# A change to a kernel

A Trainium2 kernel in raw Bass. Each change is traced through the code before it is run; then its result is given, and at the end why.

## The inputs

From the reference program:

~~~python
kernel_name = 'mk_decoder_postln_d1_seqx_r2_098e56'
~~~

The reference program's inputs, by name, type and shape:

~~~text
x: float32 [4, 1024, 512]
ctx_1024: float32 [4, 1024, 512]
mask_BxSxS2_ik1: int32 [4, 1024, 1024]
L0_attn_Wa: float32 [512, 16]
L0_attn_ba: float32 [16]
L0_attn_We: float32 [512, 16]
L0_attn_be: float32 [16]
L0_attn_Wi: float32 [512, 512]
L0_attn_Wo: float32 [512, 512]
L0_attn_Wv: float32 [512, 512]
L0_attn_Wout: float32 [512, 512]
L0_attn_chi: float32 [16]
L0_attn_beta_p: float32 [16]
L0_attn_iv_p: float32 [16]
L0_attn_ov_p: float32 [16]
L0_xattn_Wq: float32 [512, 512]
L0_xattn_bq: float32 [512]
L0_xattn_Wk: float32 [512, 512]
L0_xattn_bk: float32 [512]
L0_xattn_Wv: float32 [512, 512]
L0_xattn_bv: float32 [512]
L0_xattn_Wo: float32 [512, 512]
L0_xattn_bo: float32 [512]
L0_ffn_sim_matrix: float32 [512, 16]
L0_ffn_gates: float32 [16]
L0_ffn_q_proj: float32 [16, 512, 64]
L0_ffn_k_proj: float32 [16, 512, 64]
L0_ffn_v_proj: float32 [16, 512, 64]
L0_ffn_o_proj: float32 [16, 64, 512]
~~~

## The kernel

This version passes the check below. Parts that the changes do not touch are left out, as marked.

~~~python
import math
from contextlib import ExitStack
import concourse.bass as bass
from concourse import mybir
P = 128
B, S, D, H = 4, 1024, 512, 16
DH = D // H
KT = D // P
TT = S // P
CH = 512
NC_ = S // CH
HALF = TT // NC_
PAIRS = H // 2
EPS = 1e-5
SCALE = DH ** -0.5
MASKED = -57344.0 * 16384.0
ABSENT = -1e8
STACK_DMAS = 6
SLOTS = 3
PRING = 4
ALU = mybir.AluOpType
ACT = mybir.ActivationFunctionType
AX = mybir.AxisListType
# ... lines 24 to 28 left out
SLOT = (0, 1, 2, 0, 1, 2, 1, 0)
HALF_KINDS = ("Q", "K", "EX", "AP", "V", "CS", "st", "out", "xt", "xpad")
WIDE_KINDS = ("sm", "mneg", "sel", "RZ", "wpad")
CHUNKS = {"xk": KT, "wv": 2, "wk": 2, "wq": 2, "wo": 2}
MAXIMA = ((2, 3, 3, 3, 3, 3, 2, 2),) + ((2,) * 8,) * 4 + ((2, 3, 3, 3, 3, 3, 1, 0), (2, 2, 2, 2, 1, 0, 0, 0), (0,) * 8)
DIRECT = ((0, 1, 2, 7), (3, 4, 7), (3, 7), (3, 4, 7), (3, 7), (3, 4, 7), (3, 4, 7), tuple(range(TT)))
def block_parts(masked, p, kt):
    if not masked:
        return (0, 1)
    parts = (0, 1) if kt in DIRECT[p] else (0,)
    return parts + ((2,) if kt == TT - 1 and len(DIRECT[p]) < TT else ())
def pair_steps(masked, nxt):
    units = lambda p: [("sm", p, h, t) for h in range(2) for t in range(TT)]
    ahead = [m for p in range(1, 6) for m in units(p)] + units(7)[:7] + units(6) + units(7)[7:]
    norm_at = {n: (n,) for n in range(5)} if masked else {4: (0,)}
    steps = []
# ... lines 45 to 104 left out
def section_steps(masked, att, nxt):
    steps = []
    first = [("sm", 0, h, t) for h in range(2) for t in range(TT)]
    def with_maxima(units, rates):
        out = []
        for unit, rate in zip(units, rates):
            out.extend(unit)
            out.extend(first[:rate])
            del first[:rate]
        return out
# ... lines 115 to 143 left out
                steps += [("mask", TT + t)] + ([("mload", TT + t + 2)] if t < TT - 2 else [])
            steps += tail[t]
        steps += [("load", "wk", 0), ("load", "wk", 1)]
    else:
        steps += [step for some in tail for step in some]
    if att:
        if masked:
            steps.append(("bo",))
        steps += [("ct", t) for t in range(4)]
        for t in range(TT):
            if nxt and t < 2:
                steps += [("split", "wk", t), ("load", "wq", t)]
            steps.append(("out", t))
            if t + 4 < TT:
                steps.append(("ct", t + 4))
    elif nxt:
        for k in range(2):
            steps += [("split", "wk", k), ("load", "wq", k)]
    after = [("root",), ("ln", 0), ("ln", 1)] if att else []
    if nxt:
        store = [("store",)] if att else []
# ... lines 165 to 204 left out
class Section:
    def __init__(self, number, i, att, nxt, steps):
        self.number, self.i, self.att, self.nxt, self.steps = number, i, att, nxt, steps
        one = lambda b: bass.ds(b, 1)
        if number == 0:
            self.next_batch = one(0)
        elif number == 1:
            self.batch, self.next_batch = one(i), one(i + 1)
        else:
            self.batch = one(B - 1)
class Count:
    def __init__(self, lists, test):
        self.at = [{s: n for n, s in enumerate(s for s in steps if test(s))} for steps in lists]
        self.first, self.body = len(self.at[0]), len(self.at[1])
    def before(self, sec):
        if sec.number == 0:
            return 0
        if sec.number == 1:
            return sec.i * self.body + self.first
        return self.first + (B - 1) * self.body
    def upto(self, sec, step):
        n = self.at[sec.number][step] + 1
        if sec.number == 0:
            return n
        if sec.number == 1:
            return sec.i * self.body + self.first + n
        return self.first + (B - 1) * self.body + n
class Ring:
    def __init__(self, lists, kinds, size=2):
        self.size = size
        self.count = Count(lists, lambda s: s[0] in kinds)
        assert self.count.body % size == 0
    def place(self, sec, step):
        c, size = self.count, self.size
        n = c.at[sec.number][step]
        if sec.number == 0:
            return n % size, n // size
        if sec.number == 1:
            return (c.first + n) % size, sec.i * (c.body // size) + (c.first + n) // size
        n += c.first + (B - 1) * c.body
        return n % size, n // size
def attention(nc, masked, io):
    lists = [section_steps(masked, False, True), section_steps(masked, True, True), section_steps(masked, True, False)]
# ... lines 248 to 253 left out
        def __init__(self, test):
            self.at = [{s[1:]: n for n, s in enumerate(s for s in steps if test(s))}
                       for steps in numbered]
            self.first, self.body = len(self.at[0]), len(self.at[1])
# ... lines 258 to 281 left out
    gates = kind_count("EX")
    ctx = ExitStack()
    with ctx:
# ... lines 285 to 287 left out
        ctx.enter_context(nc.sbuf_tensor(f"arena{int(masked)}", [P, size], mybir.dt.uint8))
        start = -(-base // 64) * 64
        wide = {F32: 4, F32R: 4, BF16: 2, FP8: 1, I32: 4}
        def sb(name, shape, dt=F32, at=None):
            n = wide[dt]
            for k in shape[1:]:
                n *= k
            if at is None:
                at = start + used[0]
                used[0] += -(-n // 64) * 64
                assert used[0] + 64 <= size, (name, used[0], size)
            t = nc.alloc_sbuf_tensor_at(f"{name}_{int(masked)}", shape, dt, offset=at)
            place[name] = at
            return t
        place = {}
        sem = lambda n: ctx.enter_context(nc.semaphore(f"{n}_{int(masked)}"))
# ... lines 304 to 315 left out
        first = sb("first", [P, 4, S], F32R) if masked else qk
# ... lines 317 to 320 left out
        eye = sb("eye", [P, P])
# ... lines 322 to 339 left out
            bo = sb("bo", [P, D])
# ... lines 341 to 346 left out
        else:
# ... lines 348 to 355 left out
            over_dram = nc.dram_tensor("over_aperture", [B, H, S], F32).ap()
# ... lines 357 to 362 left out
        psum = lambda n, shape: ctx.enter_context(nc.psum_tensor(f"{n}_{int(masked)}", shape, F32))
# ... lines 364 to 366 left out
        const_in = sem("const_in")
# ... lines 368 to 373 left out
        stage_full = [sem(f"stage_full{b}") for b in range(2)]
# ... lines 375 to 416 left out
        CONSTS = 6 if masked else 7
        def chunk_parts(what, k):
            if what == "xk":
                return x_hi[:, k, :], x_lo[:, k, :]
            w = wkv if what in ("wv", "wk") else w0
            half = lambda part: w[:, part, 2 * k:2 * k + 2, :].rearrange("p k n -> p (k n)")
            return half(0), half(1)
        def alone(eng):
            eng.sem_inc(apart, 1)
        def wide_unit(eng, sec, step):
            b, n = wide_ring.place(sec, step)
            eng.wait_ge(wide_full[b], n + 1)
            return wides[b], wide_free[b]
        def half_unit(eng, sec, step):
            b, n = half_ring.place(sec, step)
            eng.wait_ge(half_full[b], n + 1)
            return halfs[b], half_free[b]
        def half_emptied(eng, sec, step):
            b, n = half_ring.place(sec, step)
            eng.wait_ge(half_free[b], n + 1)
        def pair_stacked(eng, sec, p, h, earlier=False):
            s = SLOT[p]
            n = stacks[s].before(sec) if earlier else stacks[s].upto(sec, ("stack", p))
            eng.wait_ge(stacked[s][h], n * (STACK_DMAS // 2 * 16))
        def row_landed(eng, sec, p, now):
            s = SLOT[p]
            eng.wait_ge(mrow_in[s], (rows[s].upto(sec, ("mneg", p)) if now else rows[s].before(sec)) * 16)
        def stage_landed(eng, sec, what, k):
            n = loads.upto(sec, ("load", what, k))
            b = (loads.at[sec.number]["load", what, k]) % 2
            eng.wait_ge(stage_full[b], (n + 1 - b) * 8 if sec.number != 1 else
                        sec.i * (loads.body * 8) + (loads.first + loads.at[1]["load", what, k] + 2 - b) // 2 * 16)
            return stage[:, b, :]
        block = ctx.enter_context(nc.Block(f"layer{int(masked)}"))
        @block.sync
        def _(sp):
            for t, src in ((eye, io["eye"]), (neg_eye, io["neg_eye"])):
                sp.dma_start(t[:, :], src).then_inc(const_in, 16)
            if masked:
                sp.dma_start(bq[:, :], io["bq"].rearrange("(g p) -> p g", p=P),
# ... lines 457 to 596 left out
            def split(raw, hi, lo):
                pool.tensor_scalar(hi, raw, 1.0, 0.0, ALU.mult, ALU.add)
                pool.drain()
                return pool.tensor_tensor(lo, raw, hi.bitcast(F32), ALU.subtract)
# ... lines 601 to 722 left out
            def parts(out, hi_l, lo_l, hi_r, lo_r):
                for k in range(KT):
                    for n, (a, b) in enumerate(((hi_l, hi_r), (hi_l, lo_r), (lo_l, hi_r))):
                        last = pe.matmul(out, a(k), b(k), start=(k == 0 and n == 0), stop=(k == KT - 1 and n == 2))
                return last
            def ones_rounds(p):
                return [(p, kt, part) for kt in range(TT) for part in block_parts(masked, p, kt) if part > 0]
            def chunks_ready(sec, what):
                done = ("split", what, CHUNKS[what] - 1)
                if fast(sec.number, what):
                    pe.wait_ge(lo_ready, los.upto(sec, done))
                else:
                    pe.wait_ge(pool_split, pool_splits.upto(sec, done))
# ... lines 736 to 879 left out
        def _(act):
            act.wait_ge(const_in, 16 * CONSTS)
            def run(sec):
                for step in sec.steps:
# ... lines 884 to 1018 left out
                    elif kind == "xt":
# ... lines 1020 to 1022 left out
                        act.activation(xts[c][:, :, t % HALF * P:(t % HALF + 1) * P],
                                       bank[:, :].rearrange("p (k n) -> p k n", k=KT), ACT.Copy).then_inc(free, 1)
                        if t % HALF == HALF - 1:
                            act.drain().then_inc(xt_ready, 1)
# ... lines 1027 to 1046 left out
        def _(dve):
            dve.memset(acc[:, :, :], 0.0)
            dve.sem_inc(stored, 1)
            dve.wait_ge(const_in, 16 * CONSTS)
            if masked:
                dve.memset(ones[:, :], 1.0)
# ... lines 1053 to 1090 left out
            def layer_norm(tiles):
                for q in tiles:
                    dve.tensor_scalar(y[:, q, :], y[:, q, :], mv[:, q, 0:1], rstd[:, q:q + 1],
                                      ALU.subtract, ALU.mult).then_inc(x_ready, 1)
            def turn_weights(n):
                if n == 0:
# ... lines 1097 to 1125 left out
            def run(sec):
                for step in sec.steps:
                    kind = step[0]
                    if kind in ("K", "Q") and step[1] == 0:
# ... lines 1130 to 1136 left out
                        if masked:
                            dve.scalar_tensor_tensor(out=first[:, at + 1, part], in0=bank[:, :],
                                                     scalar=(bq if kind == "Q" else bk)[:, 0:1],
                                                     in1=first[:, at, part].bitcast(F32), op0=ALU.add,
                                                     op1=ALU.subtract).then_inc(free, 1)
                        else:
                            dve.tensor_tensor(first[:, at + 1, part], bank[:, :], first[:, at, part].bitcast(F32),
                                              ALU.subtract).then_inc(free, 1)
                        dve.drain().then_inc(lo_ready, 1)
                    elif kind == "xs":
# ... lines 1147 to 1164 left out
                    elif kind == "mask":
# ... lines 1166 to 1173 left out
                        dve.tensor_scalar(mask[:, t, :], mstage[:, n % 2, :], 0, fill,
                                          ALU.is_equal, ALU.mult, saturate=False).then_inc(mstage_free, 1)
                    elif kind == "V":
                        t = step[1]
# ... lines 1178 to 1186 left out
                    elif kind == "EX":
# ... lines 1188 to 1192 left out
                        if c == 0 and sec.att:
                            dve.wait_ge(over_sent, sections.before(sec) * 16)
                            alone(dve)
                        dve.wait_ge(gate_exp, gates.upto(sec, step))
                        alone(dve)
                        over = over_gate[:, c * CH:(c + 1) * CH]
# ... lines 1199 to 1297 left out
                            root(sec, 1, ("root",))
                        layer_norm(range(HALF + 2 * n, HALF + 2 * n + 2))
            run(Section(0, None, False, True, lists[0]))
            with dve.Fori(0, B - 1) as i:
                run(Section(1, i, True, True, lists[1]))
            run(Section(2, None, True, False, lists[2]))
WS, WK = 2, 2
E = 16
HD = 64
WIDE = E * HD
FK = WIDE // P
RING = 8
INV = HD ** -0.5
BANK_KINDS = ("lg", "p", "turn", "out", "score", "prob_t", "pv", "mixed_t", "pad")
def key_halves(t):
    return range(1 if t < HALF else NC_)
def token_slot(g, tile):
    two, one, now, nxt, after = (tile(n) for n in range(g - 2, g + 3))
    keys = key_halves(one[1]) if one else ()
    order = [
        ("load", after), ("split", nxt), ("square", nxt),
        ("p", now, 0), ("turn", one), ("out", two), ("p", now, 1),
        *[("score", one, c) for c in keys],
        ("norm_root", nxt), ("var_root", two), ("p", now, 2), ("ln", two), ("p", now, 3),
        *[("prob_t", one, c) for c in keys],
        ("lg", nxt), ("p", now, 4), ("pv", one), ("store", two), ("p", now, 5), ("mixed_t", one, 0), ("mixed_t", one, 1),
        ("route", nxt),
    ]
    return [step for step in order if step[1]]
def token_sections():
    opening = lambda n: (1, n) if n >= 0 else None
    inner = lambda n: (n // TT, n % TT)
    closing = lambda n: (0, n) if n < TT else None
    first = [("load", (1, 0)), ("w", 0), ("w", 1), ("load", (1, 1)), ("split", (1, 0)), ("square", (1, 0)),
             ("lg", (1, 0)), ("norm_root", (1, 0)), ("route", (1, 0))]
    for step in token_slot(0, opening) + token_slot(1, opening):
        if step[0] == "p" and step[1] == (1, 0) and step[2]:
            first += [("w", 2 * step[2]), ("w", 2 * step[2] + 1)]
        if step[0] == "p" and step[1] == (1, 1) and step[2] < 4:
            first.append(("w", 12 + step[2]))
        first.append(step)
    body = [step for g in range(2, TT + 2) for step in token_slot(g, inner)]
    body += [("pad", n) for n in range(-sum(step[0] in BANK_KINDS for step in body) % RING)]
    return first, body, [step for g in range(2, TT + 2) for step in token_slot(g, closing)]
def expert_layer(nc, io):
    lists = [list(steps) for steps in token_sections()]
    ring = Ring(lists, BANK_KINDS, RING)
    ctx = ExitStack()
    with ctx:
# ... lines 1347 to 1349 left out
        ctx.enter_context(nc.sbuf_tensor("arena_e", [P, size], mybir.dt.uint8))
        def sb(name, shape, dt=F32):
            n = 4
            for k in shape[1:]:
                n *= k
            at = start + used[0]
            used[0] += -(-n // 64) * 64
            assert used[0] + 64 <= size, (name, used[0], size)
            return nc.alloc_sbuf_tensor_at(f"{name}_e", shape, dt, offset=at)
        sem = lambda n: ctx.enter_context(nc.semaphore(f"{n}_e"))
        w_in = sb("w_in", [P, 6, 2, KT, CH], F32R)
        w_out = sb("w_out", [P, 2, FK, D], F32R)
        w_stage = sb("w_stage", [P, WS, WK, CH])
        x_raw = sb("x_raw", [P, 2, KT, P])
        x = sb("x", [P, 2, 2, KT, P], F32R)
        y = sb("y", [P, TT, D])
        weighted = sb("weighted", [P, 2, 2 * CH])
        qk = sb("qk", [P, 2, 2, HD])
        v = sb("v", [P, TT, HD])
# ... lines 1369 to 1373 left out
        mixed_t = sb("mixed_t", [P, 2, FK, P], F32R)
        eye = sb("eye", [P, P])
        causal = sb("causal", [P, P])
        lower = sb("lower", [P, E, E])
        beats = sb("beats", [P, E, E])
        sim_raw = sb("sim_raw", [P, KT, E])
        sim_sq = sb("sim_sq", [P, KT, E])
        sim = sb("sim", [P, 2, KT, E], F32R)
        ones = sb("ones", [P, P])
        norm = sb("norm", [P, 4, E])
        gates = sb("gates", [P, E])
        lg = sb("lg", [P, E])
        pick = sb("pick", [P, E])
        rw = sb("rw", [P, TT, E])
        small = sb("small", [P, 8])
        sums = sb("sums", [P, TT])
        root = sb("root", [P, TT])
        junk = sb("junk", [P, D])
        nmax = sb("nmax", [P, 2, 2])
# ... lines 1393 to 1395 left out
        mv = sb("mv", [P, TT, 2])
        sd = sb("sd", [P, TT])
        rstd = sb("rstd", [P, TT])
        tmp = sb("tmp", [P, TT])
        bank_of = [ctx.enter_context(nc.psum_tensor(f"work{b}_e", [P, CH], F32)) for b in range(RING)]
        const_in = sem("const_in")
        setup = sem("setup")
        apart = sem("apart")
        norm_sem = sem("norm_sem")
        work_full = [sem(f"work_full{b}") for b in range(RING)]
        work_free = [sem(f"work_free{b}") for b in range(RING)]
        stage_full = [sem(f"stage_full{b}") for b in range(WS)]
        stage_free = sem("stage_free")
        w_hi = sem("w_hi")
        w_ready = sem("w_ready")
        x_in = [sem(f"x_in{b}") for b in range(2)]
        y_in = [sem(f"y_in{b}") for b in range(2)]
        x_hi = sem("x_hi")
        x_ready = sem("x_ready")
        squared = sem("squared")
# ... lines 1416 to 1428 left out
        var_ready = sem("var_ready")
        rstd_ready = sem("rstd_ready")
        y_ready = sem("y_ready")
        stored = sem("stored")
        w_chunks = [w_in[:, w, :, k:k + WK, :] for w in range(6) for k in range(0, KT, WK)]
        w_chunks += [w_out[:, :, k:k + WK, :] for k in range(0, FK, WK)]
        keys = lambda t, c: min(CH, (t + 1) * P - c * CH)
        scored = lambda t: sum(len(key_halves(q)) for q in range(t))
        def token_tile(sec, tile):
            if sec.number == 0:
                return tile[1]
            if sec.number == 1:
                return sec.i * TT + (tile[0] * TT + tile[1])
            return (B - 1) * TT + tile[1]
        def score_no(sec, tile, c):
            n = scored(tile[1]) + c
            if sec.number == 0:
                return n
            if sec.number == 1:
                return sec.i * scored(TT) + (tile[0] * scored(TT) + n)
            return (B - 1) * scored(TT) + n
        def full(eng, sec, step):
            b, n = ring.place(sec, step)
            eng.wait_ge(work_full[b], n + 1)
            return bank_of[b], work_free[b]
        def alone(eng):
            eng.sem_inc(apart, 1)
        block = ctx.enter_context(nc.Block("experts"))
        @block.sync
        def _(sp):
            for t, src in ((eye, io["eye"]), (causal, io["causal"])):
                sp.dma_start(t[:, :], src).then_inc(const_in, 16)
            sp.dma_start(sim_raw[:, :, :], io["sim"].rearrange("(k p) e -> p k e", p=P)).then_inc(const_in, 16)
            sp.dma_start(gates[:, :], io["gates"].partition_broadcast(P)).then_inc(const_in, 16)
            sp.dma_start(lower[:, :, :], io["lower"].partition_broadcast(P)).then_inc(const_in, 16)
            def run(sec):
                for step in sec.steps:
                    kind = step[0]
                    if kind == "load":
                        tile = step[1]
                        t = tile[1]
                        n = token_tile(sec, tile)
                        batch = sec.next_batch if tile[0] else sec.batch
                        if sec.number or t >= 2:
                            sp.wait_ge(x_ready, n - 1)
                            alone(sp)
                        if sec.number:
                            sp.wait_ge(stored, n * 16 - (4 * 16 - 1))
                            alone(sp)
                        sp.dma_start(x_raw[:, t % 2, :, :], io["src_t"][batch, :, t * P:(t + 1) * P]
                                     .rearrange("b (k p) s -> p (b k) s", p=P)).then_inc(x_in[t % 2], 16)
                        sp.dma_start(y[:, t, :], io["res"][batch, t * P:(t + 1) * P, :]
                                     .rearrange("b p d -> (b p) d")).then_inc(y_in[t % 2], 16)
                    elif kind == "w":
                        n = step[1]
                        if n >= WS:
                            sp.wait_ge(stage_free, n - WS + 1)
                        w, k = n // (KT // WK), n % (KT // WK) * WK
                        if w < 6:
                            src = io[("wq", "wk", "wv")[w // 2]][k * P:(k + WK) * P, (w % 2) * CH:(w % 2 + 1) * CH]
                        else:
                            k = (n - 6 * KT // WK) * WK
                            src = io["wo"][k * P:(k + WK) * P, :]
                        sp.dma_start(w_stage[:, n % WS, :, :], src.rearrange("(k p) n -> p k n", p=P))\
                          .then_inc(stage_full[n % WS], 16)
                    elif kind == "store":
                        t = step[1][1]
                        sp.wait_ge(y_ready, token_tile(sec, step[1]) + 1)
                        alone(sp)
                        sp.dma_start(io["out"][sec.batch, t * P:(t + 1) * P, :].rearrange("b p d -> (b p) d"), y[:, t, :])\
                          .then_inc(stored, 16)
            run(Section(0, None, False, True, lists[0]))
            with sp.Fori(0, B - 1) as i:
                run(Section(1, i, True, True, lists[1]))
            run(Section(2, None, True, False, lists[2]))
            sp.wait_ge(stored, 1 + B * TT * 16)
        @block.gpsimd
        def _(pool):
            pool.sem_inc(stored, 1)
            def run(sec):
                for step in sec.steps:
                    kind = step[0]
                    if kind == "split":
                        b = step[1][1] % 2
                        pool.wait_ge(x_hi, token_tile(sec, step[1]) + 1)
                        alone(pool)
                        pool.tensor_tensor(x[:, b, 1, :, :], x_raw[:, b, :, :], x[:, b, 0, :, :].bitcast(F32), ALU.subtract)
                        pool.drain().then_inc(x_ready, 1)
                    elif kind == "p" and step[2] % 2:
                        _, tile, w = step
                        t = tile[1]
                        pool.wait_ge(weighted_in, token_tile(sec, tile) * 3 + (w // 2 + 1))
                        alone(pool)
                        buf = weighted[:, (3 * t + w // 2) % 2, :]
                        for n in (CH, CH // 2, CH // 4):
                            pool.tensor_tensor(buf[:, 0:n], buf[:, 0:n], buf[:, n:2 * n], ALU.add)
                            pool.drain()
                        dst = qk[:, t % 2, w // 2, :] if w < 4 else v[:, t, :]
                        pool.tensor_tensor(dst, buf[:, 0:HD], buf[:, HD:2 * HD], ALU.add)
                        pool.drain().then_inc(summed, 1)
                    elif kind == "ln":
                        t = step[1][1]
                        pool.wait_ge(rstd_ready, token_tile(sec, step[1]) + 1)
                        alone(pool)
                        pool.tensor_scalar(y[:, t, :], y[:, t, :], mv[:, t, 0:1], rstd[:, t:t + 1],
                                           ALU.subtract, ALU.mult)
                        pool.drain().then_inc(y_ready, 1)
            run(Section(0, None, False, True, lists[0]))
            with pool.Fori(0, B - 1) as i:
                run(Section(1, i, True, True, lists[1]))
            run(Section(2, None, True, False, lists[2]))
        @block.tensor
        def _(pe):
            pe.wait_ge(setup, 1)
            pe.wait_ge(norm_sem, 1)
            for k in range(KT):
                last = pe.matmul(bank_of[0][:, 0:E], ones[:, :], sim_sq[:, k, :], start=(k == 0), stop=(k == KT - 1))
            last.then_inc(norm_sem, 1)
            pe.wait_ge(norm_sem, 5)
            def parts(out, hi_l, lo_l, hi_r, lo_r, tiles=KT):
                for k in range(tiles):
                    for n, (a, b) in enumerate(((hi_l, hi_r), (hi_l, lo_r), (lo_l, hi_r))):
                        last = pe.matmul(out, a(k), b(k), start=(k == 0 and n == 0),
                                         stop=(k == tiles - 1 and n == 2))
                return last
            def run(sec):
                for step in sec.steps:
# ... lines 1556 to 1570 left out
                    elif kind == "p":
                        w = step[2]
                        if sec.number == 0 and t == 0:
                            pe.wait_ge(w_ready, (w + 1) * KT // WK)
                        last = parts(bank[:, :], lambda k: x[:, t % 2, 0, k, :], lambda k: x[:, t % 2, 1, k, :],
                                     lambda k: w_in[:, w, 0, k, :], lambda k: w_in[:, w, 1, k, :])
# ... lines 1577 to 1586 left out
                    elif kind == "prob_t":
                        c = step[2]
                        pe.wait_ge(prob_ready, score_no(sec, tile, c) + 1)
                        for j in range(keys(t, c) // P):
                            last = pe.transpose(bank[:, j * P:(j + 1) * P], prob[:, c * CH + j * P:c * CH + (j + 1) * P],
# ... lines 1592 to 1605 left out
                    elif kind == "out":
                        if sec.number == 1 and t == 0:
                            pe.wait_ge(w_ready, len(w_chunks))
                            alone(pe)
                        pe.wait_ge(lo_ready, number * 2 + 2)
# ... lines 1611 to 1620 left out
        def _(act):
# ... lines 1622 to 1625 left out
            act.drain().then_inc(norm_sem, 1)
            def run(sec):
                for step in sec.steps:
                    kind = step[0]
                    if kind == "w":
                        n = step[1]
                        act.wait_ge(stage_full[n % WS], 16 * (n // WS + 1))
                        act.activation(w_chunks[n][:, 0, :, :], w_stage[:, n % WS, :, :], ACT.Copy).then_inc(w_hi, 1)
                        continue
                    if kind == "pad":
                        bank, free = full(act, sec, step)
                        alone(act)
                        act.drain().then_inc(free, 1)
                        continue
# ... lines 1640 to 1642 left out
                    if kind == "split":
                        act.wait_ge(x_in[t % 2], (number + (2 - t % 2)) * 8)
                        alone(act)
                        if sec.number or t >= 2:
                            act.wait_ge(weighted_in, number * 3 - 3)
                            alone(act)
                        act.activation(x[:, t % 2, 0, :, :], x_raw[:, t % 2, :, :], ACT.Copy).then_inc(x_hi, 1)
                    elif kind == "square":
                        act.wait_ge(y_in[t % 2], (number + (2 - t % 2)) * 8)
                        alone(act)
                        act.activation(junk[:, :], y[:, t, :], ACT.Square, accum_out=sums[:, t:t + 1])
                        act.drain().then_inc(squared, 1)
                    elif kind == "norm_root":
                        act.wait_ge(squared, number + 1)
                        alone(act)
                        act.activation(root[:, t:t + 1], sums[:, t:t + 1], ACT.Sqrt)
# ... lines 1659 to 1669 left out
                    elif kind == "turn":
                        bank, free = full(act, sec, step)
                        alone(act)
                        act.activation(q_t[:, :], bank[0:HD, 0:P], ACT.Copy)
                        act.activation(k_t[:, t * P:(t + 1) * P], bank[0:HD, P:2 * P], ACT.Copy).then_inc(free, 1)
                        act.drain().then_inc(turned_in, 1)
                    elif kind == "score":
# ... lines 1677 to 1685 left out
                    elif kind == "prob_t":
# ... lines 1687 to 1689 left out
                        act.activation(prob_t[:, c * 4:c * 4 + keys(t, c) // P, :].rearrange("p k n -> p (k n)"),
                                       bank[:, 0:keys(t, c)], ACT.Copy).then_inc(free, 1)
                        if c == key_halves(t)[-1]:
                            act.drain().then_inc(prob_t_ready, 1)
# ... lines 1694 to 1700 left out
            with act.Fori(0, B - 1) as i:
                run(Section(1, i, True, True, lists[1]))
            run(Section(2, None, True, False, lists[2]))
        @block.vector
        def _(dve):
            dve.memset(ones[:, :], 1.0)
            dve.wait_ge(const_in, 16 * 5)
            dve.tensor_tensor(sim_sq[:, :, :], sim_raw[:, :, :], sim_raw[:, :, :], ALU.mult)
            dve.drain().then_inc(setup, 1)
            dve.engine_nop().then_inc(norm_sem, 1)
            dve.wait_ge(norm_sem, 2)
            dve.tensor_copy(norm[:, 0, :], bank_of[0][:, 0:E])
            dve.tensor_scalar(gates[:, :], gates[:, :], -87.0, None, ALU.max)
            dve.drain().then_inc(norm_sem, 1)
            dve.wait_ge(norm_sem, 4)
            def better_root(out, sq, root_, hold):
                dve.tensor_scalar(root_, root_, 1e-12, None, ALU.max)
                dve.drain()
                dve.reciprocal(hold, root_)
                dve.drain()
                dve.tensor_tensor(hold, hold, sq, ALU.mult)
                dve.drain()
                dve.tensor_tensor(hold, hold, root_, ALU.add)
                dve.drain()
                dve.tensor_scalar(out, hold, 0.5, 1e-12, ALU.mult, ALU.max)
                dve.drain()
# ... lines 1727 to 1732 left out
            dve.drain()
            dve.reciprocal(gates[:, :], norm[:, 2, :])
            dve.tensor_copy(sim[:, 0, :, :], sim_sq[:, :, :])
            dve.drain()
            dve.tensor_tensor(sim[:, 1, :, :], sim_sq[:, :, :], sim[:, 0, :, :].bitcast(F32), ALU.subtract)
            dve.drain().then_inc(norm_sem, 1)
            def route(sec, step, number, t):
                dve.wait_ge(rooted, number + 1)
                alone(dve)
                better_root(small[:, 1:2], sums[:, t:t + 1], root[:, t:t + 1], small[:, 2:3])
                dve.reciprocal(small[:, 1:2], small[:, 1:2])
                bank, free = full(dve, sec, ("lg", step[1]))
                alone(dve)
                dve.drain()
                dve.scalar_tensor_tensor(out=lg[:, :], in0=bank[:, 0:E], scalar=small[:, 1:2], in1=gates[:, :],
                                         op0=ALU.mult, op1=ALU.subtract).then_inc(free, 1)
                dve.drain()
                me = lg[:, :].unsqueeze(2).to_broadcast([P, E, E])
                other = lg[:, :].unsqueeze(1).to_broadcast([P, E, E])
                weight = rw[:, t, :]
                dve.tensor_tensor(beats[:, :, :], other, me, ALU.is_equal)
                dve.drain()
                dve.tensor_tensor(beats[:, :, :], beats[:, :, :], lower[:, :, :], ALU.mult)
                dve.drain()
                dve.tensor_reduce(weight, beats[:, :, :], AX.X, ALU.add)
                dve.drain()
                dve.tensor_tensor(beats[:, :, :], other, me, ALU.is_gt)
                dve.drain()
                dve.tensor_reduce(pick[:, :], beats[:, :, :], AX.X, ALU.add)
                dve.drain()
                dve.tensor_tensor(weight, weight, pick[:, :], ALU.add)
                dve.tensor_scalar(lg[:, :], lg[:, :], 0.0, None, ALU.max)
                dve.drain()
                dve.tensor_reduce(small[:, 3:4], lg[:, :], AX.X, ALU.max)
                dve.drain()
                dve.tensor_scalar(pick[:, :], lg[:, :], small[:, 3:4], None, ALU.subtract)
                dve.drain().then_inc(pick_in, 1)
                dve.tensor_scalar(small[:, 4:5], small[:, 3:4], 0.0, None, ALU.is_le)
                dve.tensor_scalar(lg[:, :], lg[:, :], 0.0, None, ALU.is_gt)
                dve.drain()
                dve.tensor_scalar(weight, weight, 2.0, small[:, 4:5], ALU.is_lt, ALU.mult)
                dve.drain()
                dve.tensor_tensor(weight, weight, lg[:, :], ALU.add)
                dve.wait_ge(pick_out, number + 1)
                alone(dve)
                dve.drain()
                dve.tensor_tensor(weight, weight, pick[:, :], ALU.mult)
                dve.drain()
                dve.tensor_reduce(small[:, 5:6], weight, AX.X, ALU.add)
                dve.drain()
                dve.reciprocal(small[:, 6:7], small[:, 5:6])
                dve.drain()
                dve.tensor_scalar(weight, weight, small[:, 6:7], None, ALU.mult)
                dve.drain()
            def run(sec):
                for step in sec.steps:
                    kind = step[0]
                    if kind == "w":
                        n = step[1]
                        w = w_chunks[n]
                        dve.wait_ge(w_hi, n + 1)
                        dve.tensor_tensor(w[:, 1, :, :], w_stage[:, n % WS, :, :], w[:, 0, :, :].bitcast(F32),
                                          ALU.subtract).then_inc(stage_free, 1)
                        dve.drain().then_inc(w_ready, 1)
                        continue
                    if kind == "pad":
                        continue
                    tile = step[1]
                    t = tile[1]
                    number = token_tile(sec, tile)
                    if kind == "route":
                        route(sec, step, number, t)
                    elif kind == "p":
                        w = step[2]
                        bank, free = full(dve, sec, step)
                        alone(dve)
                        if w % 2 == 0 and (sec.number or 3 * t + w // 2 >= 2):
                            dve.wait_ge(summed, number * 3 + (w // 2 - 1))
                            alone(dve)
# ... lines 1812 to 1835 left out
                    elif kind == "pv":
                        bank, free = full(dve, sec, step)
                        alone(dve)
                        last_c = key_halves(t)[-1]
                        dve.wait_ge(prob_ready, score_no(sec, tile, last_c) + 1)
                        alone(dve)
                        over = rtot[:, t % 2:t % 2 + 1]
# ... lines 1843 to 1892 left out
def constants():
    import numpy as np
    eye = np.eye(P, dtype=np.float32)
    sign = np.where(np.arange(P) % DH < DH // 2, 1.0, -1.0).astype(np.float32).reshape(P, 1)
    return {"eye": eye, "neg_eye": -eye, "sign": sign,
            "causal": np.where(np.arange(P)[None, :] > np.arange(P)[:, None], np.float32(-1e30), np.float32(0)),
            "lower": np.tril(np.ones((E, E), np.float32), -1)}
def turned(a, axes):
    import numpy as np
    return np.ascontiguousarray(np.transpose(a, axes))
def program(nc, ins, out):
    scratch = lambda name, shape: nc.dram_tensor(name, shape, F32).ap()
# ... lines 1905 to 1908 left out
        wv=ins["L0_attn_Wv"], wo=ins["L0_attn_Wout"], wo_swapped=ins["Wout_swapped"],
        wo_turned=scratch("wo_turned", [D, D]), wa=ins["L0_attn_Wa"], we=ins["L0_attn_We"], ba=ins["L0_attn_ba"],
        be=ins["L0_attn_be"], beta=ins["L0_attn_beta_p"], iv=ins["L0_attn_iv_p"], ov=ins["L0_attn_ov_p"],
# ... lines 1912 to 1919 left out
        wk=ins["k_proj_t"], wv=ins["v_proj_t"], wo=ins["o_proj"], out=out, eye=ins["eye"],
        causal=ins["causal"], lower=ins["lower"]))
def kernel(**inputs):
# ... lines 1923 to 1942 left out
    ins = {name: nc.dram_tensor(name, a.shape, mybir.dt.from_np(a.dtype), kind="ExternalInput").ap()
           for name, a in arrays.items()}
    out = nc.dram_tensor("out", (B, S, D), F32, kind="ExternalOutput").ap()
# ... lines 1946 to 1949 left out
~~~

## The check

Each version is built for the chip and then run in the instruction-level simulator with its race detector on. The run must end, and the outputs must be finite and agree with the reference within bounds. A version can fail by a data race, a semaphore race, a deadlock, NaN or inf, wrong values, a read of memory that it has not written, or a refusal by the build. The simulator fills memory that was never written with NaN and refuses most reads of bytes that still belong to an earlier tile.

## Change 1, to the kernel above

~~~diff
--- before.py
+++ after.py
@@ -147,9 +147,11 @@
     else:
         steps += [step for some in tail for step in some]
     if att:
-        if masked:
+        if masked and nxt:
             steps.append(("bo",))
         steps += [("ct", t) for t in range(4)]
+        if masked and not nxt:
+            steps.append(("bo",))
         for t in range(TT):
             if nxt and t < 2:
                 steps += [("split", "wk", t), ("load", "wq", t)]
@@ -1301,7 +1303,7 @@
             with dve.Fori(0, B - 1) as i:
                 run(Section(1, i, True, True, lists[1]))
             run(Section(2, None, True, False, lists[2]))
-WS, WK = 2, 2
+WK = 2
 E = 16
 HD = 64
 WIDE = E * HD
@@ -1320,7 +1322,7 @@
         *[("score", one, c) for c in keys],
         ("norm_root", nxt), ("var_root", two), ("p", now, 2), ("ln", two), ("p", now, 3),
         *[("prob_t", one, c) for c in keys],
-        ("lg", nxt), ("p", now, 4), ("pv", one), ("store", two), ("p", now, 5), ("mixed_t", one, 0), ("mixed_t", one, 1),
+        ("lg", nxt), ("p", now, 4), ("raw", nxt), ("pv", one), ("store", two), ("p", now, 5), ("mixed_t", one, 0), ("mixed_t", one, 1),
         ("route", nxt),
     ]
     return [step for step in order if step[1]]
@@ -1328,11 +1330,11 @@
     opening = lambda n: (1, n) if n >= 0 else None
     inner = lambda n: (n // TT, n % TT)
     closing = lambda n: (0, n) if n < TT else None
-    first = [("load", (1, 0)), ("w", 0), ("w", 1), ("load", (1, 1)), ("split", (1, 0)), ("square", (1, 0)),
-             ("lg", (1, 0)), ("norm_root", (1, 0)), ("route", (1, 0))]
+    first = [("load", (1, 0)), ("w", 0), ("w", 1), ("split", (1, 0)), ("square", (1, 0)), ("w", 2),
+             ("lg", (1, 0)), ("norm_root", (1, 0)), ("w", 3), ("raw", (1, 0)), ("route", (1, 0)), ("load", (1, 1))]
     for step in token_slot(0, opening) + token_slot(1, opening):
-        if step[0] == "p" and step[1] == (1, 0) and step[2]:
-            first += [("w", 2 * step[2]), ("w", 2 * step[2] + 1)]
+        if step[0] == "p" and step[1] == (1, 0) and 0 < step[2] < 5:
+            first += [("w", 2 * step[2] + 2), ("w", 2 * step[2] + 3)]
         if step[0] == "p" and step[1] == (1, 1) and step[2] < 4:
             first.append(("w", 12 + step[2]))
         first.append(step)
@@ -1359,7 +1361,8 @@
         sem = lambda n: ctx.enter_context(nc.semaphore(f"{n}_e"))
         w_in = sb("w_in", [P, 6, 2, KT, CH], F32R)
         w_out = sb("w_out", [P, 2, FK, D], F32R)
-        w_stage = sb("w_stage", [P, WS, WK, CH])
+        w_in_raw = nc.alloc_sbuf_tensor_at("w_in_raw_e", [P, 6, 2, KT, CH], F32, offset=start)
+        w_out_raw = nc.alloc_sbuf_tensor_at("w_out_raw_e", [P, 2, FK, D], F32, offset=start + 4 * 6 * 2 * KT * CH)
         x_raw = sb("x_raw", [P, 2, KT, P])
         x = sb("x", [P, 2, 2, KT, P], F32R)
         y = sb("y", [P, TT, D])
@@ -1383,6 +1386,7 @@
         norm = sb("norm", [P, 4, E])
         gates = sb("gates", [P, E])
         lg = sb("lg", [P, E])
+        lg_raw = sb("lg_raw", [P, E])
         pick = sb("pick", [P, E])
         rw = sb("rw", [P, TT, E])
         small = sb("small", [P, 8])
@@ -1399,13 +1403,13 @@
         tmp = sb("tmp", [P, TT])
         bank_of = [ctx.enter_context(nc.psum_tensor(f"work{b}_e", [P, CH], F32)) for b in range(RING)]
         const_in = sem("const_in")
+        sim_in = sem("sim_in")
         setup = sem("setup")
         apart = sem("apart")
         norm_sem = sem("norm_sem")
         work_full = [sem(f"work_full{b}") for b in range(RING)]
         work_free = [sem(f"work_free{b}") for b in range(RING)]
-        stage_full = [sem(f"stage_full{b}") for b in range(WS)]
-        stage_free = sem("stage_free")
+        w_landed = [sem(f"w_landed{n}") for n in range(4)]
         w_hi = sem("w_hi")
         w_ready = sem("w_ready")
         x_in = [sem(f"x_in{b}") for b in range(2)]
@@ -1432,6 +1436,8 @@
         stored = sem("stored")
         w_chunks = [w_in[:, w, :, k:k + WK, :] for w in range(6) for k in range(0, KT, WK)]
         w_chunks += [w_out[:, :, k:k + WK, :] for k in range(0, FK, WK)]
+        w_raws = [w_in_raw[:, w, 1, k:k + WK, :] for w in range(6) for k in range(0, KT, WK)]
+        w_raws += [w_out_raw[:, 1, k:k + WK, :] for k in range(0, FK, WK)]
         keys = lambda t, c: min(CH, (t + 1) * P - c * CH)
         scored = lambda t: sum(len(key_halves(q)) for q in range(t))
         def token_tile(sec, tile):
@@ -1456,11 +1462,8 @@
         block = ctx.enter_context(nc.Block("experts"))
         @block.sync
         def _(sp):
-            for t, src in ((eye, io["eye"]), (causal, io["causal"])):
-                sp.dma_start(t[:, :], src).then_inc(const_in, 16)
-            sp.dma_start(sim_raw[:, :, :], io["sim"].rearrange("(k p) e -> p k e", p=P)).then_inc(const_in, 16)
-            sp.dma_start(gates[:, :], io["gates"].partition_broadcast(P)).then_inc(const_in, 16)
-            sp.dma_start(lower[:, :, :], io["lower"].partition_broadcast(P)).then_inc(const_in, 16)
+            sp.dma_start(sim_raw[:, :, :], io["sim"].rearrange("(k p) e -> p k e", p=P)).then_inc(sim_in, 16)
+            sp.dma_start(gates[:, :], io["gates"].partition_broadcast(P)).then_inc(sim_in, 16)
             def run(sec):
                 for step in sec.steps:
                     kind = step[0]
@@ -1480,24 +1483,31 @@
                         sp.dma_start(y[:, t, :], io["res"][batch, t * P:(t + 1) * P, :]
                                      .rearrange("b p d -> (b p) d")).then_inc(y_in[t % 2], 16)
                     elif kind == "w":
-                        n = step[1]
-                        if n >= WS:
-                            sp.wait_ge(stage_free, n - WS + 1)
-                        w, k = n // (KT // WK), n % (KT // WK) * WK
-                        if w < 6:
-                            src = io[("wq", "wk", "wv")[w // 2]][k * P:(k + WK) * P, (w % 2) * CH:(w % 2 + 1) * CH]
-                        else:
-                            k = (n - 6 * KT // WK) * WK
-                            src = io["wo"][k * P:(k + WK) * P, :]
-                        sp.dma_start(w_stage[:, n % WS, :, :], src.rearrange("(k p) n -> p k n", p=P))\
-                          .then_inc(stage_full[n % WS], 16)
+                        continue
                     elif kind == "store":
                         t = step[1][1]
                         sp.wait_ge(y_ready, token_tile(sec, step[1]) + 1)
                         alone(sp)
                         sp.dma_start(io["out"][sec.batch, t * P:(t + 1) * P, :].rearrange("b p d -> (b p) d"), y[:, t, :])\
                           .then_inc(stored, 16)
-            run(Section(0, None, False, True, lists[0]))
+            def weights(chunks):
+                for n in chunks:
+                    if n >= 8 and n % 2 == 0:
+                        sp.wait_ge(w_landed[n // 2 % 4], 32)
+                    w, k = n // (KT // WK), n % (KT // WK) * WK
+                    if w < 6:
+                        src = io[("wq", "wk", "wv")[w // 2]][k * P:(k + WK) * P, (w % 2) * CH:(w % 2 + 1) * CH]
+                    else:
+                        k = (n - 6 * KT // WK) * WK
+                        src = io["wo"][k * P:(k + WK) * P, :]
+                    sp.dma_start(w_raws[n], src.rearrange("(k p) n -> p k n", p=P))\
+                      .then_inc(w_landed[n // 2 % 4], 16)
+            run(Section(0, None, False, True, lists[0][:1]))
+            for t, src in ((eye, io["eye"]), (causal, io["causal"])):
+                sp.dma_start(t[:, :], src).then_inc(const_in, 16)
+            sp.dma_start(lower[:, :, :], io["lower"].partition_broadcast(P)).then_inc(const_in, 16)
+            weights(range(len(w_chunks)))
+            run(Section(0, None, False, True, lists[0][1:]))
             with sp.Fori(0, B - 1) as i:
                 run(Section(1, i, True, True, lists[1]))
             run(Section(2, None, True, False, lists[2]))
@@ -1545,6 +1555,7 @@
                 last = pe.matmul(bank_of[0][:, 0:E], ones[:, :], sim_sq[:, k, :], start=(k == 0), stop=(k == KT - 1))
             last.then_inc(norm_sem, 1)
             pe.wait_ge(norm_sem, 5)
+            pe.wait_ge(const_in, 16 * 3)
             def parts(out, hi_l, lo_l, hi_r, lo_r, tiles=KT):
                 for k in range(tiles):
                     for n, (a, b) in enumerate(((hi_l, hi_r), (hi_l, lo_r), (lo_l, hi_r))):
@@ -1629,8 +1640,8 @@
                     kind = step[0]
                     if kind == "w":
                         n = step[1]
-                        act.wait_ge(stage_full[n % WS], 16 * (n // WS + 1))
-                        act.activation(w_chunks[n][:, 0, :, :], w_stage[:, n % WS, :, :], ACT.Copy).then_inc(w_hi, 1)
+                        act.wait_ge(w_landed[n // 2 % 4], 32 * (n // 8 + 1))
+                        act.activation(w_chunks[n][:, 0, :, :], w_raws[n], ACT.Copy).then_inc(w_hi, 1)
                         continue
                     if kind == "pad":
                         bank, free = full(act, sec, step)
@@ -1704,7 +1715,7 @@
         @block.vector
         def _(dve):
             dve.memset(ones[:, :], 1.0)
-            dve.wait_ge(const_in, 16 * 5)
+            dve.wait_ge(sim_in, 16 * 2)
             dve.tensor_tensor(sim_sq[:, :, :], sim_raw[:, :, :], sim_raw[:, :, :], ALU.mult)
             dve.drain().then_inc(setup, 1)
             dve.engine_nop().then_inc(norm_sem, 1)
@@ -1736,16 +1747,15 @@
             dve.drain()
             dve.tensor_tensor(sim[:, 1, :, :], sim_sq[:, :, :], sim[:, 0, :, :].bitcast(F32), ALU.subtract)
             dve.drain().then_inc(norm_sem, 1)
+            dve.wait_ge(const_in, 16 * 3)
             def route(sec, step, number, t):
                 dve.wait_ge(rooted, number + 1)
                 alone(dve)
                 better_root(small[:, 1:2], sums[:, t:t + 1], root[:, t:t + 1], small[:, 2:3])
                 dve.reciprocal(small[:, 1:2], small[:, 1:2])
-                bank, free = full(dve, sec, ("lg", step[1]))
-                alone(dve)
-                dve.drain()
-                dve.scalar_tensor_tensor(out=lg[:, :], in0=bank[:, 0:E], scalar=small[:, 1:2], in1=gates[:, :],
-                                         op0=ALU.mult, op1=ALU.subtract).then_inc(free, 1)
+                dve.drain()
+                dve.scalar_tensor_tensor(out=lg[:, :], in0=lg_raw[:, :], scalar=small[:, 1:2], in1=gates[:, :],
+                                         op0=ALU.mult, op1=ALU.subtract)
                 dve.drain()
                 me = lg[:, :].unsqueeze(2).to_broadcast([P, E, E])
                 other = lg[:, :].unsqueeze(1).to_broadcast([P, E, E])
@@ -1791,8 +1801,8 @@
                         n = step[1]
                         w = w_chunks[n]
                         dve.wait_ge(w_hi, n + 1)
-                        dve.tensor_tensor(w[:, 1, :, :], w_stage[:, n % WS, :, :], w[:, 0, :, :].bitcast(F32),
-                                          ALU.subtract).then_inc(stage_free, 1)
+                        dve.tensor_tensor(w[:, 1, :, :], w_raws[n], w[:, 0, :, :].bitcast(F32),
+                                          ALU.subtract)
                         dve.drain().then_inc(w_ready, 1)
                         continue
                     if kind == "pad":
@@ -1802,6 +1812,11 @@
                     number = token_tile(sec, tile)
                     if kind == "route":
                         route(sec, step, number, t)
+                    elif kind == "raw":
+                        bank, free = full(dve, sec, ("lg", tile))
+                        alone(dve)
+                        dve.tensor_copy(lg_raw[:, :], bank[:, 0:E]).then_inc(free, 1)
+                        dve.drain()
                     elif kind == "p":
                         w = step[2]
                         bank, free = full(dve, sec, step)
~~~

### Trace

1. Hunks in order.
 - `section_steps`: for `masked and not nxt`, `("bo",)` moves from before to after `("ct", 0..3)`.
 - `WS` goes, `WK = 2` stays.
 - `token_slot`: new step `("raw", nxt)` after `("p", now, 4)`.
 - `token_sections`: the opening order of w, raw and load changes, and so do the w numbers placed before p.
 - Buffers: `w_stage` out; `w_in_raw`, `w_out_raw` (F32 aliases) and `lg_raw` in.
 - Semaphores: `stage_full[2]` and `stage_free` out; `sim_in` and `w_landed[4]` in.
 - SP: constants split over `sim_in` and `const_in`, all weights issued by `weights`, section 0 run in two slices.
 - PE: waits `const_in` 48.
 - ACT: w reads `w_raws[n]`.
 - DVE: waits `sim_in` 32, later `const_in` 48; `route` reads `lg_raw`; w subtracts in place; branch `raw` added.

2. Does the alias cover the right bytes? `w_in` is the first `sb` after the allocator's definition, so with `used[0]` starting at 0 (its initial line is left out) it lies at `start`. Its size is 6·2·4·512·4 = 98304, a multiple of 64. `w_out` then lies at `start + 98304`, equal to `start + 4 * 6 * 2 * KT * CH`. Shapes match in every dimension, so `w_raws[n]` is exactly `w_chunks[n][:, 1]`. The DMA fills [P, 2, 512]. For n = 12..15, k = (n-12)·2 = 0, 2, 4, 6 in both the source and `w_raws`. Space shrinks: 8192 bytes leave and 64 arrive.

3. Can a weight be read before it lands? There are 12 + 4 = 16 chunks. Pairs (0,1), (2,3), (4,5), (6,7) use w_landed 0..3, and (8,9)..(14,15) use them again. At n = 8 SP waits `w_landed[0] >= 32`, so both first DMAs have posted all 16 before a third may count. ACT waits 32·(n//8+1): 32 for n = 0 and 1, 64 for n = 8 and 9. Each threshold is the full total of the DMAs through that chunk's pair on that semaphore. This meets the warning in the Trainium skill's page "DMA: Bandwidth & Descriptors" that two DMAs in flight on one semaphore blur intermediate values, since no intermediate value is waited for. The SP waits depend on DMAs alone, so they cannot cycle.

4. Is the in-place split ordered? ACT reads `w_raws[n]`, writes part 0, and increments `w_hi` on completion. DVE waits `w_hi >= n + 1`, then runs `tensor_tensor(w[:, 1], w_raws[n], w[:, 0].bitcast(F32), ALU.subtract)`. ACT's read is therefore over before the overwrite. Output and in0 are the same addresses in the same order. It is fp32 `tensor_tensor`, which the page "VectorE: DVE Perf Modes" gives only 1×, so the half-way split of a 2-port mode does not arise. The output dtype stays F32R, so PE still reads a rounded operand under `w_in`. `drain().then_inc(w_ready, 1)` releases PE. No later DMA writes those bytes, hence losing `stage_free` removes no needed wait: its only waiter was the removed SP line.

5. Are all chunks split before PE needs them? Section 0 gives w0, w1, w2, w3, then 4,5 before p1; 6,7 before p2; 8,9 before p3; 10,11 before p4; none before p5. PE at tile (1,0) waits (w+1)·2: 2, 4, 6, 8, 10, 12. All 12 increments come from steps no later than p4. Chunks 12..15 precede p 0..3 of (1,1), and `out` first waits for 16 in section 1. No w step is repeated or missing.

6. Could the opening order deadlock? ACT: w0, w1, split, square, w2, norm_root, w3, route. DVE: w0..w3, raw, route. Pool's split needs `x_hi` from ACT's split. PE's lg needs setup, x and a free bank, and `raw` needs that lg. ACT's w2 and w3 need only DMAs; DVE's w2 and w3 need those. Nothing ACT runs before w3 waits for DVE's raw or route in the printed lines (part of norm_root is left out). SP has issued load (1,0) from `lists[0][:1]`, then constants and weights, then `lists[0][1:]` starting at w0, which it skips. Load (1,1) has t = 1 and section 0, so no wait. Load (1,2) waits `x_ready >= 1`, from split (1,0). ACT's split (1,1) waits x_in[1] for (1+1)·8 = 16, posted by that load. The chain closes without a cycle.

7. Do the slices disturb the counts? `ring` and `token_tile` use `lists` and tile numbers, not `sec.steps`, so the two `Section(0, ...)` objects give the same values as one. `raw` is not in `BANK_KINDS`, and the order of bank steps is unchanged, so banks and pad count stay.

8. Is the lg bank still filled, read and freed once? `raw` calls `full(dve, sec, ("lg", tile))`, copies `bank[:, 0:E]`, and increments `free`; `route` no longer does. One free per lg remains. In a steady slot PE issues lg and then p4, while DVE handles p4 and then raw, so lg was issued earlier on PE's queue. The wait comes before the PSUM read, and PE needs the free before refilling, so the bank has one engine at a time.

9. `lg_raw` is a single buffer. The copy is followed by `dve.drain()`, route reads it later on DVE, and the next raw comes a slot later, after route's closing drain. Slot by slot it is raw(1,0), route(1,0), raw(1,1), route(1,1). In route the reciprocal is followed by a drain before `small[:, 1:2]` is the scalar operand. `gates` was drained in setup. The operands are SBUF F32 [P, 16], legal for DVE.

10. Constants. `sim_raw` and `gates` are the two DMAs of `sim_in`, waited for at 32 before the first read. `eye`, `causal` and `lower` make 48 on `const_in`. PE waits 48 before any transpose with `eye`, and DVE waits 48 before `route` reads `lower` and before any score work. Pool's printed branches read none of the three, nor do ACT's printed ones. ACT's four opening lines and its score branch are left out; an activation's operands there would not include a [P, P] mask as a second tensor. Any old wait of 80 there would hang, but none is printed.

11. `raw` reaches every engine's `run`. SP and Pool match by kind and ignore it. ACT's printed chain has no such kind. PE's dispatch is left out, but it already passes over `load`, `route` and `store`.

12. `bo` handling is left out. The step is still once per section, after the same predecessors apart from four `ct`, and before `("out", 0)`; body list 1 is unchanged. Whether a count or wait couples `bo` with `ct` cannot be read here, so some risk stays.

13. Weighing: no fault follows from the printed lines. The riskiest new access is the DMA of raw weights into the lo half, followed by the in-place subtract. It is closed by `act.wait_ge(w_landed[n // 2 % 4], 32 * (n // 8 + 1))` and `dve.wait_ge(w_hi, n + 1)`. The leftover doubt is the unseen `bo` handling and ACT's opening lines. The forecast is that the version passes.

Verdict before the run: it passes the check (chance of passing: 86 in 100).

### Result

The version failed with a semaphore race.

~~~text
SemaphoreRace: SP (I-20698) increments semaphore 234:y_in1_e from 16 to 32 and is not ordered after Activation (I-24602)'s wait for it >= 16, which can be met by SP (I-20690) (incremented it to 16) and also by this update: on hardware the wait may pass after either.
~~~

## Trying a fix

SP's `load (1, 1)` brings `y_in[1]` to 16 and `load (1, 3)` to 32; Activation's wait for 16 is `square (1, 1)`, (1 + 1) * 8. `load (1, 3)` waits only for `x_ready >= 2`, reached through ACT's `split (1, 1)`, which stands before that square and proves `x_in`, not `y_in`. Before the change, SP's w11 waited `stage_free >= 10`; DVE's w9 follows ACT's w9, after the square. Removing that wait set off the race. Load 4 has the same gap on `y_in[0]`: w15's `stage_free >= 14` covered square 2, and its `stored` wait needs only 1. It is enough that load n follows square n-2, whose drain raises `squared` to n-1. Waiting for it in the shared load branch mends both; restoring stage slots would undo the change.

~~~diff
--- before.py
+++ after.py
@@ -1476,4 +1476,6 @@
                             sp.wait_ge(x_ready, n - 1)
                             alone(sp)
+                            sp.wait_ge(squared, n - 1)
+                            alone(sp)
                         if sec.number:
                             sp.wait_ge(stored, n * 16 - (4 * 16 - 1))
~~~

`squared >= n - 1` puts each new `y_in` increment after the ACT wait two tiles back, in all three sections. ACT alone raises `squared` in the printed lines, in order, so the new wait has no race of its own. Square n-2 stands right after split n-2 and needs only a load already issued, so no cycle arises. The remaining risk is another ordering that `stage_free` supplied in left-out lines, or the unseen `bo` handling. Chance of passing: 85 in 100.

The patched version passed the check.

The pass confirms that the order after Activation's wait was missing and that the patch supplies it; the patched version was not run on a chip. The load 4 gap was read from the code, and no run tested it alone. The new wait also holds back `x_raw`'s DMA, which this race does not require. A wait just before the `y` DMA would be a narrower mend. From load 5 on, `stored` likely gave the order already, through a left-out root branch.

## Why change 1 failed

An increment that a wait did not count is safe when it is ordered after the wait, or after the increments counted. The Trainium skill's "DMA: Bandwidth & Descriptors" gives the reason: two DMAs in flight on one semaphore can fill a count before the first has landed. `stage_free` protected these loads before the change. On a chip, square could read a partly landed `y[:, 1, :]` and give a wrong norm. The window is narrow; not run.

The trace in hindsight. Step 4 went wrong: "losing `stage_free` removes no needed wait: its only waiter was the removed SP line." It asked only whether bytes still needed protection. It assumed that the SP wait ordered nothing else, while SP's program order passed that wait on to every later load.

Step 6 followed load (1,2) and its `x_ready` wait for deadlock only, and never took load (1,3) or `y_in`. Step 3 applied the skill page's shared-semaphore warning to `w_landed` and closed it soundly, since SP itself waits for 32 there. The same test on `y_in` would have asked what stands in for such a wait, as SP has none on it.

Step 13's "no fault follows from the printed lines" was false, since the loads, ACT's square wait and the deleted `stage_free` wait are all printed. Its remaining doubt, `bo` and ACT's opening lines, is not what the message concerns, and the patched version passes with the `bo` move in place.

To carry over. When a change removes a wait, list the later increments that it ordered, on its own queue and on any queue that waits for that one, DMA completions included. For each wait that does not count such an increment, check that the increment is still ordered after the wait, or after the increments that the wait counts.
